# A change to a kernel

A Trainium2 kernel in raw Bass. Each change is traced through the code before it is run; then its result is given, and at the end why.

## The inputs

The reference program's inputs, by name, type and shape:

~~~text
L0_attn_dense: float32 [32, 256, 128]
L0_attn_adj_rows: int32 [16384]
L0_attn_adj_cols: int32 [16384]
L0_attn_adj_vals: float32 [16384]
L0_attn_wq: float32 [128, 32]
L0_attn_wk: float32 [128, 32]
L0_attn_wv_w: float32 [128, 128]
L0_attn_wv_b: float32 [128]
L0_attn_qkv_w: float32 [128, 1536]
L0_attn_out_w: float32 [512, 128]
L0_attn_out_b: float32 [128]
L0_attn_conv_w: float32 [8, 1, 33, 1]
L0_ffn_rhs: float32 [128, 128]
L1_attn_wq: float32 [128, 128]
L1_attn_bq: float32 [128]
L1_attn_wu: float32 [128, 128]
L1_attn_bu: float32 [128]
L1_ffn_router_w: float32 [128, 8]
L1_ffn_w0_kernel: float32 [8, 128, 688]
L1_ffn_w1_kernel: float32 [8, 128, 688]
L1_ffn_wo_kernel: float32 [8, 688, 128]
~~~

## The kernel

This version passes the check below. Parts that the changes do not touch are left out, as marked.

~~~python
from contextlib import ExitStack
import concourse.bass as bass
from concourse import mybir
F32 = mybir.dt.float32
BF16 = mybir.dt.bfloat16
I32 = mybir.dt.int32
ALU = mybir.AluOpType
ACT = mybir.ActivationFunctionType
AX = mybir.AxisListType
RMAX = bass.bass_isa.ReduceOp.max
RADD = bass.bass_isa.ReduceOp.add
P = 128
D = 128
NB, SEQ = 32, 256
# ... lines 15 to 17 left out
LEAD = 1
# ... lines 19 to 30 left out
E, CAP = 8, 256
# ... lines 32 to 36 left out
AH, AD = 16, 8
AB = SEQ // AH
CT = 256
CB = CT // AB
NC = TG * P // CT
ARENA = 22272
KR = 6 * AD
PB = 8
NPC = TG * P // (PB * AB)
QT = 4 * AB
NQ = 2 * NPC
QUAD = AH * QT
# ... lines 49 to 69 left out
def build(nc, ins, out):
    ctx = ExitStack()
    with ctx:
        def sb(name, shape, dt=F32):
            return ctx.enter_context(nc.sbuf_tensor(name, shape, dt))
        S = Sems(lambda name: ctx.enter_context(nc.semaphore(name)))
# ... lines 76 to 79 left out
        PS = ctx.enter_context(nc.psum_tensor("PS", [P, 8, 512], F32))
        TR = PS[:, 0:2, :].rearrange("p a (t d) -> p (a t) d", d=P)
        H = PS[:, 2:6, :]
        Y = PS[:, 6:8, :]
# ... lines 84 to 93 left out
        pick = sb("pick", [P, 2 * PB], BF16)
        join = sb("join", [P, AD], BF16)
# ... lines 96 to 127 left out
        mxl, sml, rcl = [carve_small((TG,)) for _ in range(3)]
        e18 = carve_small((2, TG))
        gate = [carve_small((2, TG)) for _ in range(2)]
        sel = carve_small((2, TG))
        keep = carve_small((2, TG))
        slot = carve_small((2, TG))
        scf = carve_small((2, TG))
        off = carve_small((2 * (TG + 1), E)).rearrange("p (k t) e -> p k t e", k=2)
        cnt1 = carve_small((E,))
        gidx = [sb("gidx%d" % p, [P, 2, TG], I32) for p in range(2)]
        sidx = [sb("sidx%d" % p, [P, 2, TG], I32) for p in range(2)]
        AR = sb("AR", [P, ARENA])
        class Arena:
            def __init__(self, start):
                self.at = start
            def take(self, shape, dt=F32):
                n = 1
                for v in shape:
                    n *= v
                words = n if dt != BF16 else (n + 1) // 2
                a = AR[:, self.at:self.at + words]
                self.at += words
                assert self.at <= ARENA, self.at
                if dt != F32:
                    a = a.bitcast(dt)
                if len(shape) == 2:
                    a = a.rearrange("p (a b) -> p a b", a=shape[0])
                if len(shape) == 3:
                    a = a.rearrange("p (a b c) -> p a b c", a=shape[0], b=shape[1])
                return a
        ar = Arena(0)
        KA = [ar.take((2, QUAD), BF16) for _ in range(DEPTH)]
        QA = [ar.take((2 * QUAD,), BF16) for _ in range(DEPTH)]
        VA = [ar.take((PB, 2, 32)) for _ in range(2)]
        QP = ar.take((NPC, 3, 2 * QT), BF16)
        EX = Arena(ar.at).take((8, 512))
        hid = [ar.take((HBLK, CAP)) for _ in range(2)]
        gl = [ar.take((512,)) for _ in range(2)]
        osb = ar.take((AH, CT // 4))
        mx = [ar.take((2, PB)) for _ in range(2)]
        mrest, mmid = ar.take((P,)), ar.take((P,), BF16)
        MP = [ar.take((P,), BF16) for _ in range(2)]
# ... lines 170 to 178 stand in the diff
        ohb = ar.take((2, TG * E), BF16)
        raw, lg, t64a, t64b, pos2 = (ar.take((TG, E)), ar.take((TG, E)), ar.take((TG, E)), ar.take((TG, E)),
                                     ar.take((2, TG, E)))
        oh = ar.take((2, TG, E))
        m_end = ar.at
        ar = Arena(0)
        wqkv = ar.take((3 * HEADS * DH,))
        wout = ar.take((4, D))
        qE = ar.take((WQK,))
        kE = ar.take((WQK,))
        wob = ar.take((D,))
        cw = ar.take((4, CONV_K))
        Wadj = ar.take((2, SEQ))
        mT = ar.take((NB * LM,))
        avg = ar.take((SEQ // LSEG // 2,))
        blk = ar.take((P,))
        hmask = ar.take((2, 512))
        ident2 = ar.take((2, P))
        b_keep = ar.at
        er, ecl, ev = ar.take((EC,), I32), ar.take((EC,), I32), ar.take((EC,))
        erf, ecf, evh, evm, evl, evt = [ar.take((EC,)) for _ in range(6)]
        evb = ar.take((EC,), BF16)
        iota = ar.take((SEQ,), BF16)
        iotai = ar.take((SEQ,), I32)
        ER = ar.take((DEEP, SEQ), BF16)
        EK = ar.take((DEEP, SEQ), BF16)
        EV = ar.take((DEEP, 3, SEQ), BF16)
        zrow = ar.take((SEQ,), BF16)
        xq = ar.take((TG, D))
        ar.at = b_keep
        dT0 = ar.take((SEQ,))
        qT0, kT0 = ar.take((4, SEQ)), ar.take((4, SEQ))
        v0 = ar.take((2, 512))
        vTp = ar.take((4, SEQ + 2 * PAD))
        S2 = ar.take((HEADS, 8, LM))
        QL = ar.take((NB * LM,))
        KL = ar.take((NB * LM,))
        p_start = ar.at
        ql0, kl0 = ar.take((4, LM)), ar.take((4, LM))
        XB, XBT, Z, ZT, PTs, U = [ar.take((2, P)) for _ in range(6)]
        bs = ar.take((220,))
        at3 = QL.rearrange("p (h k) -> p h k", h=4)[:, 0:2, :]
# ... lines 221 to 233 left out
        QD = dram("QD", (NPC, 3, P, 2 * QT), BF16)
        KD = dram("KD", (NQ, 3, P, QT), BF16)
        OD = dram("OD", (AD + 1, AH, TG * P))
# ... lines 237 to 246 left out
        for d in range(AD):
            flat.append((bqp[d * AH:(d + 1) * AH, 0:1],
                         ins["L1_attn_bq"].rearrange("(g d o) -> d g o", d=AD, o=1)[d]))
# ... lines 250 to 286 left out
        def ln_act(act, l, g, to=xn):
# ... lines 288 to 290 left out
            def rows(lo):
                if lo == 0:
                    hold(act, S["ln_sc"], l + 1)
# ... lines 294 to 298 left out
        SIDE2 = Y[:, 1, :]
# ... lines 300 to 312 left out
        def turn_act(act, u):
            def half(h):
                act.wait_ge(S["trx"], 2 * u + h + 1)
                act.copy(xnT[:, h * HT * P:(h + 1) * HT * P], SIDE).then_inc(S["xnT"], 1)
# ... lines 317 to 324 left out
        def q_dve(dve, n, g, l, rows, where):
            tmp, side, qT, qI = where
            ch = Chain(dve, S["q_ch"], n * Q_CH)
            def quant():
# ... lines 329 to 335 left out
                if where is ROUND_Q:
# ... lines 337 to 355 left out
        def q_pool(pool, n, where):
            tmp, _, _, qI = where
            hold(pool, S["q_t"], TG * (n + 1))
# ... lines 359 to 381 left out
        def lm_dve(dve, g):
            dve.wait_ge(S["lm_mm"], g + 1)
            dve.tensor_copy(mT[:, bass.ds(g * TG * NLT, TG * NLT)], Y[:, 1, 0:TG * NLT]).then_inc(S["lm_cp"], 1)
        def lm_pe(pe, g):
            pe.wait_ge(S["ln_xn"], TG * (ln2(g) + 1))
            pe.wait_ge(S["lm_cp"], LEAD + g)
            for t in range(TG):
                mm = pe.matmul(Y[:, 1, t * NLT:(t + 1) * NLT], xn[:, t, :], avg, start=True, stop=True)
# ... lines 390 to 439 left out
        def e_turn_act(act, n):
            def half(h):
                act.wait_ge(S["e_tr"], 2 * n + h + 1)
                act.copy(xnT2[:, h * HT * P:(h + 1) * HT * P], SIDE2).then_inc(S["e_xT"], 1)
# ... lines 444 to 542 left out
        def scatter_pool(pool, p, g, before):
            tab = table(p, g)
            hold(pool, S["m_idx%d" % tab], filled(p, g))
            if before is not None:
                for b in range(2):
                    hold(pool, S["m_ld%d" % b], 16 * E // 2 * (before + 1))
# ... lines 549 to 553 left out
        def gather_pool(pool, p, g, n, v):
            hold(pool, S["m_st"], LEAD + 16 * E * (n + 1))
            if not (isinstance(v, int) and v == 0):
                hold(pool, S["m_cmb"], v)
# ... lines 558 to 585 left out
        def experts_dve(dve, n, beside):
            for e in range(E):
                for hp in range(NHP):
                    i = e * NHP + hp
                    beside(i)
                    if n is None:
# ... lines 592 to 599 left out
        def experts_act(act, n, beside):
            def turned(e):
                if e == 0:
                    act.wait_ge(S["m_xt"], n + 1)
                act.copy(xeT[e % 2], PS[:, 0, 0:CAP]).then_inc(S["m_xeT"], 1)
            def across(e):
# ... lines 606 to 609 left out
                act.copy(yT, Y[:, 0, 0:CAP]).then_inc(S["m_yt"], 1)
            def store(p, e):
                if e >= E - 2:
                    act.wait_ge(S["m_yu"], 2 * n + e - (E - 2) + 1)
                act.wait_ge(S["m_st"], LEAD + 16 * (E * n + e))
                act.copy(ysb.rearrange("p a b -> p (a b)"), PS[:, 0, CAP:2 * CAP]).then_inc(S["m_ysb"], 1)
                act.wait_ge(S["m_ysb"], E * n + e + 1)
                act.dma_start(YE[p][e * CAP:(e + 1) * CAP, :].rearrange("(s p) d -> p s d", p=P),
                              ysb).then_inc(S["m_st"], 16)
            p = beside.p
            for e in range(E):
                for hp in range(NHP):
                    i = e * NHP + hp
                    beside(i)
                    if n is None:
# ... lines 625 to 641 left out
            if n is not None:
# ... lines 643 to 645 left out
        def experts_pe(pe, n, beside):
# ... lines 647 to 656 left out
            def second(e):
# ... lines 658 to 660 left out
                for b in range(HBLK):
                    rows = slice(0, P) if b + 1 < HBLK else T1
                    mm = pe.matmul(Y[:, 0, 0:CAP], WO[rows, e, b, :], hid[e % 2][rows, b, :],
# ... lines 664 to 675 left out
            for e in range(E):
                for hp in range(NHP):
                    i = e * NHP + hp
                    beside(i)
                    if n is None:
# ... lines 681 to 700 left out
                if n is not None and e >= 1:
                    second(e - 1)
            if n is not None:
# ... lines 704 to 715 left out
        def experts_open_sp(sp, p, g, n):
            if n is not None:
# ... lines 718 to 720 left out
        def experts_sp(sp, p, n, beside):
            for e in range(E):
                beside(e)
                if n is not None and e >= 2:
                    load_xe(sp, p, n, e)
        A_CH = 2 + NPC * 4 + 4
        NS = NC * CB
        def scored(i):
            return min(NS, i + PB + 6, PB + 2 * (i + 1))
# ... lines 730 to 734 left out
        KP = [tmp[:, 0:TG // 2, :], tmp[:, TG // 2:, :], osb]
        KP = [v.rearrange("p a b -> p (a b)")[:, 0:TG * P // 2].bitcast(BF16) for v in KP]
        def queries(c, b):
            return QA[c % DEPTH].rearrange("p (g b t) -> p b g t", g=AH, b=PB)[:, b]
# ... lines 739 to 743 left out
            ch.link(dve.tensor_copy(QP[:, :, 1, :], by_piece(r1)))
            dve.tensor_tensor(QP[:, :, 2, :], by_piece(r1), QP[:, :, 1, :], ALU.subtract).then_inc(S["a_qp"], 1)
        def afront_act(act, n):
            def half(h):
                act.wait_ge(S["a_q"], 2 * n + h + 1)
                sl = slice(h * 512, (h + 1) * 512)
                act.activation(qTf[:, sl], SIDE, ACT.Identity, bias=bqp[:, 0:1])
                act.activation(QP[:, h * NPC // 2:(h + 1) * NPC // 2, 0, :], by_piece(SIDE), ACT.Identity,
                               bias=bqp[:, 0:1]).then_inc(S["a_hi"], 1)
            return lambda: half(0), lambda: half(1)
        def afront_pe(pe, n, u):
            def half(h):
                if h == 0:
                    pe.wait_ge(S["xnT"], 2 * u + 2)
                else:
                    pe.wait_ge(S["a_hi"], 2 * n + 1)
                for k in range(2):
                    at = h * 512 + k * CT
                    mm = pe.matmul(SIDE[:, k * CT:(k + 1) * CT], wqT[:, :],
                                   xnT[:, at:at + CT].rearrange("p (j r t) -> p r j t", j=4, r=4),
                                   start=True, stop=True)
                mm.then_inc(S["a_q"], 1)
            return lambda: half(0), lambda: half(1)
        def load_kq(sp, n, c):
            kr = KD[2 * c:2 * c + 2].rearrange("q a (d g) t -> (a d) q (g t)", g=AH)
            qr = QD[c].rearrange("a (d g) t -> (a d) (g t)", g=AH)
            for lo, hi, a in ((0, 24, 0), (24, 40, 0), (40, 48, 0)):
                sp.dma_start(KA[c % DEPTH][lo:hi, :, :], kr[a:a + hi - lo, :, :]
                             ).then_inc(S["a_kq%d" % (c % DEPTH)], 16)
            for lo, hi, a in ((0, 8, 0), (8, 16, 0), (16, 24, 0), (24, 32, 8), (32, 40, 8), (40, 48, 16)):
                sp.dma_start(QA[c % DEPTH][lo:hi, :], qr[a:a + hi - lo, :]).then_inc(S["a_kq%d" % (c % DEPTH)], 16)
        def afront_sp(sp, n):
            sp.wait_ge(S["a_qp"], n + 1)
            sp.dma_start(QD.rearrange("c a p t -> p (c a) t"), QP.rearrange("p c a t -> p (c a) t")
                         ).then_inc(S["a_qd"], 16)
            sp.wait_ge(S["a_kp"], 3 * (n + 1))
            for a in range(3):
                sp.dma_start(KD[:, a].rearrange("q p t -> p q t"), KP[a].rearrange("p (q t) -> p q t", t=QT)
                             ).then_inc(S["a_qd"], 16)
            sp.wait_ge(S["a_qd"], 64 * (n + 1))
            for c in range(DEPTH):
                load_kq(sp, n, c)
# ... lines 786 to 792 stand in the diff
                    i = QP[:, :, a, r * QT:(r + 1) * QT].rearrange("p c (j t) -> p c t j", j=4)
                    k = pool.tensor_copy(o, i)
# ... lines 795 to 803 stand in the diff
            R = 2 * PB
            def values(c):
                dve.wait_ge(S["a_vt"], NPC * n + c + 1)
                if c >= 2:
                    dve.wait_ge(S["a_slot"], NS * n + PB * (c - 1) + 3)
                dve.tensor_copy(VA[c % 2].rearrange("p b h w -> p (b h) w")[:, :, 0:AD],
                                side_bank(c).rearrange("p (b d) -> p b d", d=AD)).then_inc(S["a_va"], 1)
            def maxima(c, b):
                if PB * c + b < SEP:
                    dve.wait_ge(S["a_s1"], SEP * n + PB * c + b + 1)
                else:
                    dve.wait_ge(S["a_slot"], NS * n + slot_of(PB * c + b) + 1)
                if b == 0 and c >= 2:
                    dve.wait_ge(S["a_mxT"], NPC * n + c - 1)
                dve.tensor_reduce(mx[c % 2][:, :, b], score_bank(c, b).rearrange("p (h q) -> p h q", h=2), AX.X,
                                  ALU.max).then_inc(S["a_mx"], 1)
            def parts(c):
                dve.wait_ge(S["a_mxT"], NPC * n + c + 1)
                if c >= 2:
                    dve.wait_ge(S["a_slot"], PB * (NPC * n + c - 1))
                mt, hi = side_bank(c)[0:R, :], MP[c % 2][0:R, :]
                ch.link(dve.tensor_scalar(hi, mt, -1.0, None, ALU.mult))
                ch.link(dve.scalar_tensor_tensor(mrest[0:R, :], mt, -1.0, hi, ALU.mult, ALU.subtract))
                ch.step(dve.tensor_copy(MP[c % 2][32:32 + R, :], mrest[0:R, :]))
                ch.link(dve.tensor_copy(mmid[0:R, :], mrest[0:R, :]))
                dve.tensor_tensor(MP[c % 2][64:64 + R, :], mrest[0:R, :], mmid[0:R, :],
                                  ALU.subtract).then_inc(S["a_mp"], 1)
            if beside is None:
                return [lambda b=b: maxima(0, b) for b in range(PB)] + [lambda: parts(0), lambda: values(0)]
            done = PB
            for i in range(NS):
                c, li = divmod(i, PB)
                beside(i)
                if n is None:
                    continue
                for j in range(done, scored(i)):
                    maxima(j // PB, j % PB)
                done = scored(i)
                if c + 1 < NPC:
                    if li == 2:
# ... lines 844 to 859 stand in the diff
                if n is None:
# ... lines 861 to 867 stand in the diff
        def attend_pe(pe, n, beside, stored=None):
            def values(c):
                pe.wait_ge(S["a_mp"], NPC * n + max(c, 1))
                for b in range(PB):
                    for h in range(2):
                        j = b * 2 + h
                        mm = pe.matmul(side_bank(c)[:, j * AD:(j + 1) * AD], keys(c, 3 * AD, h, b),
                                       join[0:3 * AD, :], start=True, stop=True)
                mm.then_inc(S["a_vt"], 1)
            def scores(c, b):
# ... lines 878 to 884 stand in the diff
                    mm = pe.matmul(score_bank(c, b)[:, h * 256:(h + 1) * 256], keys(c, P, h, b),
                                   queries(c, b), start=True, stop=True)
                if PB * c + b < SEP:
                    mm.then_inc(S["a_s1"], 1)
            def maxima(c):
                pe.wait_ge(S["a_mx"], PB * (NPC * n + c + 1))
                if c >= 1:
                    pe.wait_ge(S["a_va"], NPC * n + c + 1)
                pe.transpose(side_bank(c)[0:2 * PB, :], mx[c % 2].rearrange("p a b -> p (a b)"),
                             ident[:, :]).then_inc(S["a_mxT"], 1)
            def shifted(i):
                c, b = divmod(i, PB)
                o = H[:, 2 + i % 2, :]
                if i >= 2:
                    pe.wait_ge(S["a_ex"], NS * n + i - 1)
                for h in range(2):
                    pe.matmul(o[:, h * 256:(h + 1) * 256], keys(c, P, h, b), queries(c, b), start=(h == 0),
                              stop=False, skip_group_check=True)
                if b == 0:
                    pe.wait_ge(S["a_mp"], NPC * n + c + 1)
                for q in range(2):
                    mm = pe.matmul(o.rearrange("p (h q t) -> p q h t", h=2, q=2)[:, q],
                                   pick[0:MROWS, q * PB + b:q * PB + b + 1].broadcast_to([MROWS, P]),
                                   MP[c % 2][0:MROWS, :].rearrange("p (o t) -> p o t", o=1).broadcast_to([MROWS, 2, P]),
                                   start=False, stop=True, skip_group_check=True)
                mm.then_inc(S["a_slot"], 1)
            def products(c, r):
# ... lines 912 to 922 stand in the diff
                if c == NPC - 1 and r == 1:
                    mm.then_inc(S["a_pv"], 1)
            if beside is None:
                return [lambda b=b: scores(0, b) for b in range(PB)] + [lambda: maxima(0), lambda: values(0)]
            done = PB
            for i in range(NS):
                c, li = divmod(i, PB)
                beside(i)
                if n is None:
                    continue
                for j in range(done, scored(i)):
                    scores(j // PB, j % PB)
                done = scored(i)
                shifted(i)
                if c + 1 < NPC:
                    if li == 2:
                        if c == 0:
                            pe.wait_ge(S["m_ysb"], stored)
                        values(c + 1)
                    if li == 5:
                        maxima(c + 1)
                if li == 5:
                    products(c, 0)
                if li == 1 and c >= 1:
                    products(c - 1, 1)
            if n is not None:
                products(NPC - 1, 1)
        def attend_sp(sp, n, beside):
            for c in range(NC):
                beside(c)
                if n is None:
                    continue
                for p in (2 * c, 2 * c + 1):
                    if p + DEPTH < NPC:
                        sp.wait_ge(S["a_slot"], PB * (NPC * n + p + 1))
                        load_kq(sp, n, p + DEPTH)
# ... lines 959 to 968 stand in the diff
        def atail_dve(dve, n, g, ch):
            def divide(q):
                sl = slice(q * 256, (q + 1) * 256)
                if q == 0:
                    dve.wait_ge(S["a_num"], 16 * 9 * (n + 1))
                ch.link(dve.reciprocal(xnT[:, sl], xnT[:, sl]))
                dve.tensor_tensor(nf[:, sl], nf[:, sl], xnT[:, sl], ALU.mult).then_inc(S["a_on"], 1)
            def bias():
                xg = X[:, bass.ds(g * TG, TG), :]
                dve.tensor_tensor(xg, xg, bu[:, :].rearrange("p (o d) -> p o d", o=1).broadcast_to([P, TG, D]),
                                  ALU.add).then_inc(S["a_bu"], 1)
            def add(h):
                dve.wait_ge(S["a_bu"], n + 1)
                dve.wait_ge(S["a_y"], 2 * n + h + 1)
                xg = X[:, bass.ds(g * TG + h * HT, HT), :]
                dve.tensor_tensor(xg, xg, side_tiles(), ALU.add).then_inc(S["a_add"], 1)
                if h == 1:
                    dve.wait_ge(S["a_add"], 2 * n + 2)
                    dve.nop().then_inc(S["x_done"], 1)
            return [lambda q=q: divide(q) for q in range(4)] + [lambda: add(0), lambda: add(1), bias]
        def atail_pe(pe, n):
            def half(h):
                pe.wait_ge(S["a_on"], 4 * n + 2 * h + 2)
                if h == 1:
                    pe.wait_ge(S["a_add"], 2 * n + 1)
                for t in range(HT):
                    u = h * HT + t
                    mm = pe.matmul(SIDE[:, t * P:(t + 1) * P], nf[:, u * P:(u + 1) * P], wuT[:, :],
                                   start=True, stop=True)
                mm.then_inc(S["a_y"], 1)
            return lambda: half(0), lambda: half(1)
        def hold(eng, sem, v):
            eng.wait_ge(sem, v)
            eng.sem_inc(S["held"], 1)
        B_STEPS = {
            "b_pe": [("t1", 1), ("qk", 1), ("v", 1), ("a3", 1), ("cs", 1), ("xt", 1), ("a3t", 1), ("a1", 1),
                     ("m3", 1), ("a1t", 1), ("wm", 1), ("o", 1), ("y", 1), ("et", 1), ("qe", 1), ("sc", 1)],
            "b_act": [("dT", 1), ("qT", 1), ("vT", 1), ("a3e", 2), ("ex2", 1), ("XBT", 1), ("a3T", 1),
                     ("a1e", 1), ("a1T", 1), ("qe0", 1), ("eal", 1)],
            "b_dve": [("kT", 1), ("v0", 1), ("nmx3", 1), ("sh", 1), ("sm", 1), ("cmx", 1), ("gm", 1),
                     ("a3n", 1), ("a1s0", 1), ("a1s", 1), ("a1n", 1), ("M3", 1), ("zinv", 1), ("Wm", 2),
                     ("oT", 1), ("enc", 1), ("eT", 1), ("ke0", 1), ("araw", 2), ("nam", 1)],
# ... lines 1011 to 1049 left out
        def b_pe(pe):
# ... lines 1051 to 1065 left out
            for u in range(2):
                mm = pe.matmul(Y[:, u, :], dT0[:, u * P:(u + 1) * P], wqkv[:, 1024:1536], start=True, stop=True)
# ... lines 1068 to 1094 left out
            for c in range(4):
                for j in range(2):
                    mm = pe.matmul(Y[32 * c:32 * c + 32, j, 0:SEQ], ql0[64 * j:64 * j + 64, c, :],
# ... lines 1098 to 1116 left out
            for u in range(2):
                for c in range(4):
                    for j in range(2):
                        mm = pe.matmul(Y[:, j, u * P + c * 32:u * P + c * 32 + 32],
# ... lines 1121 to 1171 left out
            for u in range(2):
                o = Y[:, 0, u * P:(u + 1) * P]
# ... lines 1174 to 1186 left out
            for u in range(2):
                mm = pe.matmul(Y[:, 1, u * SEQ:(u + 1) * SEQ], qe0[0:WQK, u * P:(u + 1) * P], ke0[0:WQK, :],
                               start=True, stop=True)
            mm.then_inc(B("sc")[0], 1)
        def b_act(act):
# ... lines 1192 to 1195 left out
            act.copy(dT0, PS[:, 0, 0:SEQ]).then_inc(B("dT")[0], 1)
# ... lines 1197 to 1201 left out
            act.copy(vTp[:, :, PAD:PAD + SEQ],
                     PS[:, 0:2, :].rearrange("p a (b n) -> p (a b) n", n=SEQ)).then_inc(B("vT")[0], 1)
            for c in range(4):
# ... lines 1205 to 1210 left out
                for i in range(4):
                    act.copy(S2[32 * i:32 * i + 32, 2 * c + 1, :, :],
# ... lines 1213 to 1215 left out
            for hg in range(2):
                act.activation(at3[:, hg, :], Y[:, hg, 0:SEQ], ACT.Exp, bias=nmx3[:, hg:hg + 1],
# ... lines 1218 to 1222 left out
            act.copy(XBT.rearrange("p a b -> p (a b)"), PS[:, 0, 0:2 * P]).then_inc(B("XBT")[0], 1)
            act.wait_ge(*B("a3t", 1))
            act.copy(at3T.rearrange("p a b -> p (a b)"), H[:, 0, :]).then_inc(B("a3T")[0], 1)
# ... lines 1226 to 1228 left out
            act.copy(at1T.rearrange("p a b -> p (a b)"), H[:, 0, :]).then_inc(B("a1T")[0], 1)
# ... lines 1230 to 1232 left out
            with act.Fori(0, PINV) as it:
                act.wait_ge(S["pv_p"], it + 1)
                act.copy(PTs.rearrange("p a b -> p (a b)"), H[:, 1, 0:2 * P]).then_inc(S["pv_pt"], 1)
# ... lines 1236 to 1238 left out
            act.copy(xg0[:, :, :].rearrange("p a b -> p (a b)"), Y[:, 0, 0:2 * P]).then_inc(S["xg0"], 1)
            act.wait_ge(*B("qe", 1))
            act.copy(qe0[0:WQK, :], H[0:WQK, 0, 0:SEQ]).then_inc(B("qe0")[0], 1)
# ... lines 1242 to 1244 left out
        def b_pool(pool):
# ... lines 1246 to 1249 left out
            hold(pool, *B("gm", 1))
            pool.partition_all_reduce(gall, gmx, P, RMAX).then_inc(B("gall")[0], 1)
            hold(pool, *B("araw", 2))
            pool.partition_all_reduce(amx, araw, P, RMAX).then_inc(B("amx")[0], 1)
            hold(pool, *B("eal", 1))
# ... lines 1255 to 1281 left out
        def edges_act(act, g, lo, hi):
            for j in range(lo, hi):
                q = j % DEEP
                hold(act, S["ed_v"], 3 * EG * g + 3 * j + 1)
# ... lines 1286 to 1288 left out
        def b_dve(dve):
# ... lines 1290 to 1299 left out
            dve.tensor_copy(v0, Y).then_inc(B("v0")[0], 1)
# ... lines 1301 to 1311 left out
            ch.link(dve.tensor_reduce(mx3, Y[:, :, 0:SEQ], AX.X, ALU.max))
# ... lines 1313 to 1335 left out
            y4 = Y[:, :, 0:SEQ].rearrange("p j (a k) -> p j a k", k=LM)
# ... lines 1337 to 1396 left out
            for u in range(2):
                dve.tensor_tensor_reduce(out=cacc[:, u, :], in0=Y[:, 1, u * SEQ:(u + 1) * SEQ], in1=Wadj[:, u, :],
# ... lines 1399 to 1410 left out
        EXPERTS = (("m0", 0), ("m1", -2))
# ... lines 1412 to 1414 left out
        class Round:
            def __init__(self, i, r=None):
                self.i, self.r = i, r
            def has(self, d):
                return self.r is not None or 0 <= self.i + d < NG
            def g(self, d):
                return self.i + d if self.r is None else self.r + (self.i + d)
            def run(self, seq, kind, back=0):
                n = 0
                for j in range(FIRST, self.i - back + 1):
                    for name, d in seq:
                        if j == self.i - back and name == kind:
                            return n if self.r is None else self.r * len(seq) + n
                        n += 0 <= j + d < NG
            def heavy(self, kind, d):
                return self.run(EXPERTS, kind) if self.has(d) else None
        class Beside:
            def __init__(self, p=None):
                self.at, self.p = {}, p
            def __call__(self, slot):
                for f in self.at.get(slot, ()):
                    f()
            def put(self, *pairs):
                for slot, f in pairs:
                    self.at.setdefault(slot, []).append(f)
        FIRST_SCORES = [4 + 2 * b for b in range(PB + 2)]
        def hasten(R, heavy, light):
            if R.i != 0:
                return light
            for slot in sorted(light.at):
                heavy.put(*((slot * HP // NS, f) for f in light.at[slot]))
# ... lines 1446 to 1453 left out
        def r1_beside(R):
            if R.has(-2):
                return "m0" if R.r is not None or R.i < NG else "attention" if R.i == NG else "round before"
# ... lines 1457 to 1459 left out
        def round_dve(dve):
            def r1(R):
# ... lines 1462 to 1464 left out
                return [(0, lambda: hold(dve, S["x_done"], NG + R.run(UPDATES, "a", 1) + 1)),
                        (0, ln[0]), (1, ln[1]), (3, ln[2]), *zip((11, 14, 15, 16, 18, 19, 20, 21), rt)]
            def one(R):
# ... lines 1468 to 1470 left out
                if r1_beside(R) == "m0":
                    b.put(*r1(R))
                if R.has(-3):
                    cc = combine_dve(dve, 1, R.g(-3), R.run(SUMS, "c1"))
                    b.put((7, cc[0]), (8, cc[1]), (9, cc[2]), (10, cc[3]))
                n = R.g(-1) if R.has(-1) else None
                ch = None if n is None else Chain(dve, S["a_ch"], n * A_CH + 2)
                if n is not None:
                    b.put(*zip(FIRST_SCORES, attend_dve(dve, n, ch, None)))
                m0, b = b, Beside()
                if R.has(1):
# ... lines 1482 to 1484 left out
                    b.put((8, lambda: hold(dve, S["x_done"], NG + R.run(UPDATES, "q", 1) + 1)),
                          (8, lr[0]), (9, lr[1]), (11, lr[2]), *zip((26, 28, 36, 38, 41, 42, 44, 45), rt))
                b = hasten(R, m0, b)
                if R.has(0):
                    cc = combine_dve(dve, 0, R.g(0), R.run(SUMS, "c0"))
                    b.put((32, cc[0]), (33, cc[1]), (34, cc[2]), (35, cc[3]))
                if r1_beside(R) == "attention":
                    b.put(*r1(R))
# ... lines 1493 to 1495 left out
                if R.has(-1):
                    ta = atail_dve(dve, n, n, ch)
                    b.put((2, ta[6]), (4, ta[0]), (4, ta[1]), (5, ta[2]), (5, ta[3]), (7, ta[4]), (9, ta[5]))
                if R.has(2):
# ... lines 1500 to 1504 left out
                    b.put((0, le[0]), (1, le[1]), (2, le[2]), (9, ee[0]), (10, ee[1]), (12, ee[2]), (13, ee[3]),
                          (13, lambda: hold(dve, S["x_done"], NG + R.run(UPDATES, "e") + 1)),
                          (13, lq_[0]), (14, lq_[1]), (15, lq_[2]), (18, qq[0]), (20, qq[1]), (21, qq[2]), (22, qq[3]))
                if R.has(0):
                    g = R.g(0)
                    la = ln_dve(dve, L_MAIN + R.run(NORMS, "a"), g)
                    b.put((3, lambda: hold(dve, S["x_done"], NG + R.run(UPDATES, "c0") + 1)),
                          (3, la[0]), (4, la[1]), (6, la[2]),
                          (19, lambda: afront_dve(dve, g, Chain(dve, S["a_ch"], g * A_CH))))
                if R.i == NG:
                    b.put(*((late(slot), f) for slot, f in r1(NEXT)))
                experts_dve(dve, R.heavy("m1", -2), b)
                if n is not None:
                    assert ch.k == A_CH - 2
            rounds(dve, one)
        def round_act(act):
            def r1(R):
                g = R.g(-2)
                ln = ln_act(act, L_MAIN + R.run(NORMS, "r1"), g)
                tr = turn_act(act, R.run(TURNS, "r1"))
                return [(2, ln[0]), *zip((4, 4, 5, 5), ln[1:]), (7, tr[0]), (9, tr[1]),
                        (12, lambda: route_act(act, R.run(ROUTES, "r1")))]
            def one(R):
                if R.i == 0:
                    act.wait_ge(S["a_ones"], ONES)
                b = Beside(0)
                if r1_beside(R) == "m0":
                    b.put(*r1(R))
                m0, b = b, Beside()
                if R.has(1):
                    g = R.g(1)
                    lr = ln_act(act, L_MAIN + R.run(NORMS, "r0"), g)
                    t0 = turn_act(act, R.run(TURNS, "r0"))
                    b.put((10, lr[0]))
                    if R.has(-2):
                        b.put((16, lambda: hold(act, S["m_scatter1"], 256 * (R.g(-2) + 1))))
                    elif R.i == 0:
                        b.put((16, lambda: hold(act, S["m_scatter0"], 256)))
                    b.put(*zip((16, 17, 18, 19), lr[1:]), (21, t0[0]), (23, t0[1]),
                          (27, lambda: route_act(act, R.run(ROUTES, "r0"))))
                b = hasten(R, m0, b)
                if r1_beside(R) == "attention":
# ... lines 1547 to 1554 stand in the diff
                    ta = turn_act(act, R.run(TURNS, "a"))
                    fa = afront_act(act, g)
                    b.put((5, la[0]))
                    if R.has(1):
                        b.put((7, lambda: hold(act, S["m_scatter0"], 256 * (R.g(1) + 1))))
                    b.put(*zip((7, 7, 8, 8), la[1:]), (12, ta[0]), (14, ta[1]), (15, fa[0]), (18, fa[1]))
                if R.has(2):
                    ge = R.g(2)
                    le = ln_act(act, L_MAIN + R.run(NORMS, "e"), ge, xn2)
                    lq_ = ln_act(act, L_MAIN + R.run(NORMS, "q"), ge, xn2)
                    te = e_turn_act(act, ge)
                    ee = e_act(act, ge)
                    if R.has(0):
                        b.put((6, lambda: hold(act, S["m_cmb"], R.run(SUMS, "c0") + 1)))
                    b.put((1, le[0]), *zip((3, 3, 4, 4), le[1:]), (6, te[0]), (7, te[1]),
                          (10, ee[0]), (11, ee[1]), (11, ee[2]), (14, lq_[0]),
                          (16, lambda: act.wait_ge(S["e_fin"], ge + 1)), *zip((16, 16, 17, 17), lq_[1:]))
                if R.i == NG:
                    b.put((late(4), lambda: hold(act, S["m_scatter1"], 256 * (NG - 1))))
                    b.put(*((late(slot), f) for slot, f in r1(NEXT)))
                experts_act(act, R.heavy("m1", -2), b)
            rounds(act, one)
        def round_pe(pe):
            def r1(R):
                u = R.run(TURNS, "r1")
                tr = turn_pe(pe, L_MAIN + R.run(NORMS, "r1"), u)
                rt = route_pe(pe, u, R.run(ROUTES, "r1"))
                return [(6, tr[0]), (8, tr[1]), (10, rt[0]), (17, rt[1])]
            def one(R):
                b = Beside()
                if r1_beside(R) == "m0":
                    b.put(*r1(R))
                n = R.g(-1) if R.has(-1) else None
                if n is not None:
                    if R.has(1):
                        b.put((FIRST_SCORES[0], lambda: pe.wait_ge(S["x_done"], NG + R.run(UPDATES, "q", 1) + 1)))
                    b.put(*zip(FIRST_SCORES, attend_pe(pe, n, None)))
                m0, b = b, Beside()
                if R.has(1):
                    g = R.g(1)
                    t0 = turn_pe(pe, L_MAIN + R.run(NORMS, "r0"), R.run(TURNS, "r0"))
                    rt = route_pe(pe, R.run(TURNS, "r0"), R.run(ROUTES, "r0"))
                    b.put((20, t0[0]), (22, t0[1]), (24, rt[0]), (40, rt[1]))
                b = hasten(R, m0, b)
                if r1_beside(R) == "attention":
                    b.put(*r1(R))
                experts_pe(pe, R.heavy("m0", 0), m0)
                attend_pe(pe, n, b, E * R.run(EXPERTS, "m1"))
                b = Beside()
                if R.has(-1):
                    ta = atail_pe(pe, n)
                    b.put((6, ta[0]), (8, ta[1]))
                if R.has(2):
# ... lines 1608 to 1611 left out
                    b.put((5, te[0]), (6, te[1]), (8, ee[0]), (9, ee[1]), (20, qq[0]), (21, qq[1]), (22, qq[2]))
                if R.has(0):
# ... lines 1614 to 1616 left out
                    if R.has(-1):
                        b.put((11, lambda: pe.wait_ge(S["a_add"], 2 * n + 2)))
                    b.put((11, tr[0]), (13, tr[1]), (15, fa[0]), (17, fa[1]))
                if n is not None and R.has(-2):
                    pe.wait_ge(S["a_osb"], 4 * NC * (n + 1))
                if R.i == NG:
                    b.put(*((late(slot), f) for slot, f in r1(NEXT)))
                experts_pe(pe, R.heavy("m1", -2), b)
            rounds(pe, one)
        ONES = 4 * DEPTH + 2 * 3
        def ones_pool(pool):
# ... lines 1628 to 1634 left out
            for k in range(2):
                ch.link(pool.memset(VA[k], 0.0))
                ch.link(pool.memset(VA[k][:, :, :, AD:AD + 1], 1.0))
                ch.link(pool.memset(MP[k], 0.0))
            assert ch.k == ONES
        def round_pool(pool):
            def one(R):
                def settled():
                    if R.has(1):
                        hold(pool, S["x_done"], NG + R.run(UPDATES, "q", 1) + 1)
                if R.has(-2) and R.i == NG + 1:
                    scatter_pool(pool, 1, R.g(-2), R.run(EXPERTS, "m1", 1))
                if R.has(-3):
                    settled()
                    gather_pool(pool, 1, R.g(-3), R.run(EXPERTS, "m1", 1), R.run(SUMS, "c1"))
                if R.has(-2) and R.i != NG + 1:
                    scatter_pool(pool, 1, R.g(-2), R.run(EXPERTS, "m1", 1) if R.has(-3) else None)
                if R.has(0) and R.i != 0:
                    settled()
                    gather_pool(pool, 0, R.g(0), R.run(EXPERTS, "m0"), R.run(SUMS, "c0"))
                if R.has(1):
                    scatter_pool(pool, 0, R.g(1), R.run(EXPERTS, "m0") if R.has(0) else None)
# ... lines 1657 to 1666 left out
        def round_sp(sp):
            def one(R):
                b = Beside()
                if R.has(-3):
# ... lines 1671 to 1675 left out
                    b.put((5, store))
                experts_sp(sp, 0, R.heavy("m0", 0), b)
                b = Beside()
                if R.has(-2):
                    b.put((NC - 1 if R.i == NG else 1, lambda: experts_open_sp(sp, 1, R.g(-2), R.heavy("m1", -2))))
                attend_sp(sp, R.g(-1) if R.has(-1) else None, b)
                b = Beside()
                if R.has(-1):
                    b.put((3, lambda: atail_sp(sp, R.g(-1))))
                experts_sp(sp, 1, R.heavy("m1", -2), b)
                if R.has(1):
                    experts_open_sp(sp, 0, R.g(1), R.run(EXPERTS, "m0", -1))
# ... lines 1688 to 1694 left out
        def _(sp):
            for name in ("x_load", "lm_cp", "m_st"):
                sp.sem_inc(S[name], LEAD)
            sp.sem_inc(S["ed_mm"], DEEP)
            with sp.Fori(0, NG) as g:
                sp.wait_ge(S["x_load"], LEAD + 16 * g)
# ... lines 1701 to 1712 left out
        def _(pool):
# ... lines 1714 to 1752 left out
            ch.step(pool.tensor_tensor(pick[0:MROWS, :], identb[0:MROWS, 0:2 * PB], identb[0:MROWS, 32:32 + 2 * PB],
                                       ALU.add))
            ch.link(pool.tensor_tensor(join[0:3 * AD, :], identb[0:3 * AD, 0:AD], identb[0:3 * AD, AD:2 * AD],
                                       ALU.add))
            ch.step(pool.tensor_tensor(pick[0:MROWS, :], pick[0:MROWS, :], identb[0:MROWS, 64:64 + 2 * PB], ALU.add))
            ch.link(pool.tensor_tensor(join[0:3 * AD, :], join[0:3 * AD, :], identb[0:3 * AD, 2 * AD:3 * AD],
# ... lines 1759 to 1768 left out
            pool.tensor_copy(tmp[:, 7, :].rearrange("p (d g) -> p d g", g=AH),
                             tmp[:, 2, :].rearrange("p (g d) -> p d g", g=AH)).then_inc(S["w_pm"], 1)
# ... lines 1771 to 1775 left out
        def _(act):
# ... lines 1777 to 1784 left out
            act.copy(wqT[:, :].rearrange("p (d g) -> p d g", g=AH),
                     TR[:, 0, :].rearrange("p (g d) -> p d g", g=AH)).then_inc(S["w_cp"], 1)
            act.copy(wuT[:, :], TR[:, 1, :]).then_inc(S["w_cp"], 1)
# ... lines 1788 to 1790 left out
            def first_act(g):
# ... lines 1792 to 1796 left out
                if not last:
                    hold(act, S["q_t"], TG * (g + 1))
# ... lines 1799 to 1804 left out
                hold(act, S["lm_cp"], LEAD + g)
# ... lines 1806 to 1815 left out
        def _(dve):
# ... lines 1817 to 1831 left out
            dve.tensor_copy(qrhs[:, :], Y[:, 0, 0:64].bitcast(BF16)).then_inc(S["r_cp"], 1)
            dve.tensor_copy(RS[:, :], Y[:, 1, 0:P]).then_inc(S["r_cp"], 1)
# ... lines 1834 to 1836 left out
            dve.wait_ge(S["x_load"], LEAD + 16)
            for part in ln_dve(dve, 0, 0):
                part()
            def first_dve(g):
# ... lines 1841 to 1845 left out
                if not last:
                    hold(dve, S["x_load"], LEAD + 16 * (g + 2))
# ... lines 1848 to 1860 left out
                hold(dve, S["x_done"], g + 1)
# ... lines 1862 to 1874 left out
        def _(pe):
# ... lines 1876 to 1883 left out
            pe.transpose(Y[:, 0, 0:64].bitcast(BF16), tmp[:, 4, 0:64].bitcast(BF16), identb[:, :])
            pe.matmul(Y[:, 1, 0:P], tmp[:, 6, :], tmp[:, 5, :], start=True, stop=True).then_inc(S["r_tr"], 1)
# ... lines 1886 to 1922 left out
~~~

## The check

Each version is built for the chip and then run in the instruction-level simulator with its race detector on. The run must end, and the outputs must be finite and agree with the reference within bounds. A version can fail by a data race, a semaphore race, a deadlock, NaN or inf, wrong values, a read of memory that it has not written, or a refusal by the build. The simulator fills memory that was never written with NaN and refuses most reads of bytes that still belong to an earlier tile. The race detector takes semaphore waits and drains, with what follows from them, as order. Queue order serves between TensorE's matmuls and transposes, except in the row-tile case below; on another engine it does not order a compute instruction's write after an earlier compute instruction's read, whatever the distance. It also counts as data races, when nothing orders them, two engines on one PSUM bank and 32-partition quadrant, reads included; two matmuls from different row tiles of one tiling mode into one bank and quadrant; and two Pool instructions in which different Q7 cores both read or both write the same 16 partitions, the cores being counted from each operand's start partition. A wait on an engine's compute instruction covers its earlier compute instructions. Most reads of SBUF or PSUM bytes last written under another tensor's name are refused, padding included.

## Change 1, to the kernel above

~~~diff
--- before.py
+++ after.py
@@ -170,9 +170,11 @@
         qTf = tmp[:, :, :].rearrange("p a b -> p (a b)")
         r1 = xn[:, :, :].rearrange("p a b -> p (a b)")
         xe = [ar.take((2, D)) for _ in range(2)]
+        sums = Arena(ar.at).take((AH, CT // 4))
         xeT = [ar.take((CAP,)) for _ in range(2)]
         ysb = ar.take((2, D))
         yT = ar.take((CAP,))
+        OS = (sums, osb)
         yg = ar.take((2, TG, D))
         xn2 = ar.take((TG, D))
         tmp2, xnT2 = yg[:, 0], yg[:, 1].rearrange("p t d -> p (t d)")
@@ -786,7 +788,8 @@
         def afront_pool(pool, n):
             hold(pool, S["a_qp"], n + 1)
             if not isinstance(n, int) or n > 0:
-                hold(pool, S["a_od"], 64 * NC * n)
+                for k in range(2):
+                    hold(pool, S["a_od%d" % k], 32 * NC * n)
             for a in range(3):
                 for r in range(2):
                     o = KP[a].rearrange("p (c r x j) -> p r c x j", r=2, x=AB, j=4)[:, r]
@@ -795,9 +798,11 @@
                     if r == 1:
                         k.then_inc(S["a_kp"], 1)
         def score_bank(c, b):
-            if c >= 1:
-                return H[:, b % 2, :]
-            return Y[:, 1, :]
+            if c == 0:
+                return Y[:, 1, :]
+            return (H[:, 0, :], H[:, 1, :], Y[:, 1, :])[(PB * (c - 1) + b) % 3]
+        def sum_bank(r):
+            return Y[:, 0, r % 2 * 256:(r % 2 + 1) * 256].rearrange("p (g t) -> p g t", g=AH)
         def side_bank(c):
             return Y[:, 1, 0:P] if c == 0 else PS[:, 0, 0:P]
         def attend_dve(dve, n, ch, beside):
@@ -844,16 +849,18 @@
                         values(c + 1)
                     if li == 6:
                         parts(c + 1)
-        def attend_act(act, n, beside):
+        def attend_act(act, n, beside, stored=None):
             def out(c, r):
                 if 4 * c + r + 1 < NQ:
                     act.wait_ge(S["a_slot"], NS * n + 4 * (4 * c + r) + 7)
                 else:
                     act.wait_ge(S["a_pv"], n + 1)
-                if r == 0 and c >= 1:
-                    act.wait_ge(S["a_od"], 64 * (NC * n + c))
-                act.copy(osb[:, :, r * AB:(r + 1) * AB],
-                         Y[:, r % 2, 0:256].rearrange("p (g t) -> p g t", g=AH)).then_inc(S["a_osb"], 1)
+                if r == 0 and c == 0:
+                    act.wait_ge(S["m_st"], stored)
+                if r == 0 and c >= 2:
+                    act.wait_ge(S["a_od%d" % (c % 2)], 64 * (NC // 2 * n + c // 2))
+                act.copy(OS[c % 2][:, :, r * AB:(r + 1) * AB],
+                         sum_bank(r)).then_inc(S["a_osb"], 1)
             for i in range(NS):
                 c, li = divmod(i, PB)
                 beside(i)
@@ -861,7 +868,7 @@
                     continue
                 act.wait_ge(S["a_slot"], NS * n + i + 1)
                 act.activation(EX[:, li, :], H[:, 2 + i % 2, :], ACT.Exp, scale=A_SCALE).then_inc(S["a_ex"], 1)
-                if i % 4 == 3 and i > 4:
+                if i % 4 == 2 and i > 4:
                     out(i // 16 if i % 16 > 4 else i // 16 - 1, (i // 4 - 1) % 4)
             if n is not None:
                 out(NC - 1, 3)
@@ -878,7 +885,9 @@
                 if b == 0:
                     pe.wait_ge(S["a_kq%d" % (c % DEPTH)], 16 * 9 * (NPC // DEPTH * n + c // DEPTH + 1))
                 if c >= 1:
-                    pe.wait_ge(S["a_mx"], PB * (NPC * n + c) + b - 1)
+                    pe.wait_ge(S["a_mx"], PB * (NPC * n + c) + b - 2)
+                    if c == 1 and b == 2:
+                        pe.wait_ge(S["a_va"], NPC * n + 1)
                 elif b >= 1:
                     pe.wait_ge(S["a_mx"], PB * NPC * n + b)
                 for h in range(2):
@@ -912,11 +921,11 @@
                 pe.wait_ge(S["a_ex"], PB * (NPC * n + c) + 4 * r + 4)
                 if r == 0:
                     pe.wait_ge(S["a_va"], NPC * n + c + 1)
-                if c >= 1:
-                    pe.wait_ge(S["a_osb"], 2 * (NPC * n + c) + r - 1)
+                if c >= 1 or r == 1:
+                    pe.wait_ge(S["a_osb"], 2 * (NPC * n + c) + r)
                 for h in range(2):
                     for j in range(4):
-                        mm = pe.matmul(Y[32 * j:32 * j + 32, r, 0:256], VA[c % 2][:, 4 * r + j, h, :],
+                        mm = pe.matmul(Y[32 * j:32 * j + 32, 0, r * 256:(r + 1) * 256], VA[c % 2][:, 4 * r + j, h, :],
                                        EX[:, 4 * r + j, h * 256:(h + 1) * 256],
                                        start=(h == 0), stop=(h == 1), skip_group_check=True,
                                        tile_position=(0, 32 * j))
@@ -959,10 +968,11 @@
                 sp.wait_ge(S["a_osb"], 4 * (NC * n + c + 1))
                 for j in range(4):
                     sp.dma_start(OD[:, :, c * CT + j * 64:c * CT + (j + 1) * 64],
-                                 osb[32 * j:32 * j + AD + 1, :, :]).then_inc(S["a_od"], 16)
+                                 OS[c % 2][32 * j:32 * j + AD + 1, :, :]).then_inc(S["a_od%d" % (c % 2)], 16)
         nf = tmp[:, :, :].rearrange("p a b -> p (a b)")
         def atail_sp(sp, n):
-            sp.wait_ge(S["a_od"], 64 * NC * (n + 1))
+            for k in range(2):
+                sp.wait_ge(S["a_od%d" % k], 32 * NC * (n + 1))
             sp.dma_start(nf, OD[0:AD].rearrange("d g t -> (d g) t")).then_inc(S["a_num"], 16)
             for d in range(AD):
                 sp.dma_start(xnT[d * AH:(d + 1) * AH, :], OD[AD]).then_inc(S["a_num"], 16)
@@ -1547,8 +1557,10 @@
                     b.put(*r1(R))
                 experts_act(act, R.heavy("m0", 0), m0)
                 n = R.g(-1) if R.has(-1) else None
-                attend_act(act, n, b)
+                attend_act(act, n, b, LEAD + 16 * E * R.run(EXPERTS, "m1"))
                 b = Beside(1)
+                if n is not None:
+                    b.put((0, lambda: act.wait_ge(S["a_od0"], 32 * NC * (n + 1))))
                 if R.has(0):
                     g = R.g(0)
                     la = ln_act(act, L_MAIN + R.run(NORMS, "a"), g)
~~~

### Trace

1. The hunks in order.
- Arena: `sums`, (16, 64) fp32, opened at the place of `xeT`. `OS = (sums, osb)`.
- `afront_pool`: the single `a_od` hold becomes holds on `a_od0` and `a_od1`, value 32·NC·n each.
- `score_bank` rotates H0, H1, Y1 for c >= 1. `sum_bank` uses the halves of Y0.
- `attend_act`: new `stored` wait on `m_st`, per-parity waits, `out` moved from i%4==3 to i%4==2.
- PE `scores`: `a_mx` threshold drops by one, and a wait on `a_va` is added at c=1, b=2.
- PE `products`: both r go to Y bank 0, and `a_osb` threshold rises by one.
- `attend_sp`/`atail_sp`: DMA source `OS[c % 2]`, semaphores per parity.
- `round_act`: passes `stored`; slot 0 of the m1 part waits for `a_od0`.

2. Sizes. The loop bounds fit TG=8: NC=4, CB=16, NS=64, NPC=8, NQ=16. `sums` has 16·64 = 1024 words. Behind `xe` stand xeT (2·256), ysb (256) and yT (256), also 1024. So `sums` covers exactly those three and neither `xe` nor `yg`. All are views of the one tensor `AR`, so no name changes.

3. Can `out(0,0)` write `sums` while m0 still uses xeT, yT or ysb? PE reads xeT and yT inside the experts. ACT has waited `a_slot` for `shifted(6)`, later on the PE queue, and matmuls finish in program order. ysb is read by DMA, whose completions are `m_st`. The wait is `LEAD + 16 * E * R.run(EXPERTS, "m1")`. In round 1 the run count is 2 (m0 of rounds 0 and 1): LEAD+256, all sixteen stores. In round NG, without m0, the count covers every earlier expert pass. ACT issued those DMAs itself before, so the wait cannot block for ever.

4. Then m1 rewrites xeT over `sums`. `sums` is read by DMAs for c=0 and c=2, 4·16 each, so 128 per n. The slot-0 wait is 32·4·(n+1) = 128(n+1), exactly that. `beside(i)` stands before the expert work at e=0, and the lambda is put first into `b`. It also runs in round 1, where m1 is absent, so the next m0 is protected too. ACT's own earlier writes are ordered through `a_osb` and the DMA. Could SP be stuck first? The old `out(3,0)` already waited for the c=2 DMA, so no new dependence on SP appears.

5. Double buffer inside one attention. c=2 waits `a_od0 >= 64*(2n+1)`, the c=0 DMAs; c=3 waits `a_od1 >= 64*(2n+1)`, the c=1 DMAs. Outstanding DMAs of neighbouring c count on different semaphores, and c=2's cannot issue before `out(2,*)`, so no increments mix. This answers the Trainium skill's warning about two in-flight DMAs sharing one semaphore.

6. `osb` at c=1 has no wait of its own. It is also KP[2]. Pool writes it after holding both `a_od` semaphores at 128n, so last round's c=3 read is done. The KP DMA counts into `a_qd`, SP waits 64(n+1) before `load_kq`, PE waits `a_kq`, and ACT waits `a_slot`. That chain orders `out(1,0)`.

7. Schedule of `out`. With k=4c+r: i=6 gives (0,0), i=10 (0,1), i=18 gives i//16-1=0 and (4-1)%4=3, so (0,3); i=62 gives (3,2), then (3,3) after the loop. PE issues products k after `shifted(4k+5)`. `out` k waits 4k+7, which is `shifted(4k+6)`, so the products are complete. The last one waits `a_pv`, incremented by the last products.

8. Bank 0 now holds both halves, so PE writing half 1 against ACT reading half 0 would be a collision of one bank and quadrant. Products k wait `a_osb >= 16n+k`, hence copies 0..k-1 are complete. For k=0 there is no `a_osb` wait in the attention; step 11 deals with it. Bits: `start` clears the bank's bits for the quadrant, but only one half is open at a time, and data stay. The four j fall in four column quadrants, each with h=0 then h=1.

9. Deadlock through the tighter `a_osb`? Products k+1 stand at PE i=4k+9 and need `out` k, at ACT i=4k+6, which needs only `shifted(4k+6)`. `shifted(4k+9)` itself needs `a_ex` through 4k+7, after `out` k. Products 15 need `out` 14 at i=62. No cycle.

10. Score banks. With j=8c+b the new wait is `a_mx >= 64n+j-2`, so maxima j-3 is done, matching period 3. j=11 goes to H0 after j=8; j=13 to Y1 after j=10. For j=8 the value 6 is weaker than before, yet PE's `maxima(0)` has already waited for 8. j=10 takes Y1 from `side_bank(0)`. DVE reads that in `parts(0)` and `values(0)`, the latter incrementing `a_va`; `a_va >= 8n+1` covers both. `values(0)` on DVE precedes its loop, so there is no cycle. The DVE's own waits (`a_s1` or `slot_of`, unseen) concern when a score is written; `scored` is unchanged.

11. Leaving the attention. The last Y1 score is j=61; PE's `maxima(7)` waits `a_mx >= 64(n+1)` before any encoder turn writes Y1. Y0 is next written by `second`, after the wait `a_osb` 16(n+1) where m1 runs. In round 1 that wait is skipped, but `atail_pe` at slot 6 follows `a_on`, `a_num`, both `a_od`, and all `a_osb`. That also closes k=0 of the following round.

12. Other possible users of Y1 beside the attention: turns and the a-front name SIDE; its bank and route's are left out. The earlier code already had PE and ACT on Y1 throughout the attention from i=9. In time, the extra window i=1..8 meets only r1's turns in round NG.

13. Semaphores: `a_od` is renamed in every printed place; one more is needed. How `Sems` allocates and how many remain is left out. `atail_sp` waits for both at 128(n+1).

14. Forecast: the riskiest access is `sums` over ysb/xeT/yT, closed by the `m_st` wait before and the `a_od0` wait in slot 0 after. The shared Y0 bank is closed by the raised `a_osb` threshold. No fault follows from the printed lines; the version should pass.

Verdict before the run: it passes the check (chance of passing: 86 in 100).

### Result

The version passed the check. It also gave the right result on a Trainium2 chip.

## Why change 1 passed

A near version failed with a data race:

~~~text
PsumBankConflict: PSUM bank conflict (core 0): PE WRITE(PS) and the earlier Activation READ(PS) both use PSUM bank 6, partitions 0-31, and nothing orders them: the earlier instruction is Activation instruction #743 and engine PE is only synchronized with Activation instructions through #742.
Prior Instruction I-3874 : ACT TensorCopy wait:S[m_st]>=257 out=[dt.float32@AR_set+16736:[[22272, 128], [64, 16], [1, 16]]] in=[dt.float32@PS_set+3072:[[4096, 128], [1, 256]]]  update:S[a_osb]++1
[cut]
~~~

From that version to this one (the hunks that bear on the fault; 5 others are left out):

~~~diff
--- before.py
+++ after.py
@@ -868,5 +869,5 @@
                 act.wait_ge(S["a_slot"], NS * n + i + 1)
                 act.activation(EX[:, li, :], H[:, 2 + i % 2, :], ACT.Exp, scale=A_SCALE).then_inc(S["a_ex"], 1)
-                if i % 4 == 3 and i > 4:
+                if i % 4 == 2 and i > 4:
                     out(i // 16 if i % 16 > 4 else i // 16 - 1, (i // 4 - 1) % 4)
             if n is not None:
@@ -919,6 +922,6 @@
                 if r == 0:
                     pe.wait_ge(S["a_va"], NPC * n + c + 1)
-                if c >= 1:
-                    pe.wait_ge(S["a_osb"], 2 * (NPC * n + c) + r - 1)
+                if c >= 1 or r == 1:
+                    pe.wait_ge(S["a_osb"], 2 * (NPC * n + c) + r)
                 for h in range(2):
                     for j in range(4):
~~~

The weak point is PSUM bank 6, `Y[:, 0]`, which now holds both sum halves: PE must not fill one while ACT copies the other out. The bank conflict rule, in the PSUM skill page and in the message, counts bank and quadrant rather than address, so disjoint halves still conflict.

`if c >= 1 or r == 1:` with `2 * (NPC * n + c) + r` makes the k-th products of an attention, from k = 1 on, wait for 16n+k copies, so every earlier copy is done.

The near version waited one copy less, and not at all for c = 0, r = 1. Its message names the copy with `S[m_st]>=257` from PS+3072, which is 6·512, the first half of bank 6: `out(0, 0)`. The PE write is likely `products(0, 1)`. That waits for `a_ex` 8, the Exp of i = 7. With `i % 4 == 3` the copy came just after that Exp, which fits "#743" against "through #742".

Moving the copy to `i % 4 == 2` puts it before that Exp, so the `a_ex` wait covers it as well. Either edit alone seems to order this pair; neither was run alone.

The trace in hindsight. The forecast was right, and step 8 decided it: `a_osb >= 16n+k` is what the near version lacked. It did not use the second cover, whose order step 9 states only for its deadlock check: products k+1 wait for `a_ex` 4k+8, and copy k at i = 4k+6 precedes that Exp.

Step 9 is false where `out` k "needs only `shifted(4k+6)`". The `out` of r = 0 also waits for `m_st` when c = 0 and for `a_od0` or `a_od1` when c >= 2. No cycle follows, since those increments come from earlier stores.

Step 3's LEAD+256 agrees with the message's 257. Step 2 infers TG; steps 10, 12 and 13 lean on left-out lines (`slot_of`, SIDE, `Sems`). The result settles these doubts for this version.

To carry over. When two PSUM buffers that were in separate banks are packed into halves of one bank and share a quadrant, recount each wait between the writer and the reader of the other half: the writer's waits must now cover the copy just before it, from the first trip on, by a wait for that copy, for a later compute instruction of the same engine, or for something that follows from it.
